# A change to a kernel

A Trainium2 kernel in raw Bass. Each change is traced through the code before it is run; then its result is given, and at the end why.

## The inputs

The reference program's inputs, by name, type and shape:

~~~text
x: float32 [8, 100, 256]
ctx_512: float32 [8, 361, 128]
L0_attn_Wk: float32 [256, 256]
L0_attn_bk: float32 [256]
L0_attn_Wv: float32 [256, 1024]
L0_attn_bv: float32 [1024]
L0_attn_Wf: float32 [1024, 256]
L0_attn_bf: float32 [256]
L0_xattn_Wq: float32 [256, 256]
L0_xattn_bq: float32 [256]
L0_xattn_Wk: float32 [128, 256]
L0_xattn_bk: float32 [256]
L0_xattn_Wv: float32 [128, 256]
L0_xattn_bv: float32 [256]
L0_ffn_W_shared: float32 [256, 256]
L0_ffn_b_shared: float32 [256]
L0_ffn_W_experts: float32 [8, 256, 256]
L0_ffn_b_experts: float32 [8, 256]
L0_ffn_W_router: float32 [8, 256]
L0_ffn_b_router: float32 [8]
L1_attn_w_qkv: float32 [768, 256]
L1_attn_w_proj: float32 [256, 256]
L1_attn_b_proj: float32 [256]
L1_xattn_Wq: float32 [256, 256]
L1_xattn_bq: float32 [256]
L1_xattn_Wk: float32 [128, 256]
L1_xattn_bk: float32 [256]
L1_xattn_Wv: float32 [128, 256]
L1_xattn_bv: float32 [256]
L1_xattn_Wo: float32 [256, 256]
L1_xattn_bo: float32 [256]
L1_ffn_centroids: float32 [8, 256]
L1_ffn_routing_bias: float32 [8]
L1_ffn_Wfc_r: float32 [8, 1024, 256]
L1_ffn_Wproj_r: float32 [8, 256, 1024]
L1_ffn_Wfc_sh: float32 [2, 1024, 256]
L1_ffn_Wproj_sh: float32 [2, 256, 1024]
L2_attn_w_qkv: float32 [256, 768]
L2_attn_b_qkv: float32 [768]
L2_attn_w_proj: float32 [256, 256]
L2_attn_b_proj: float32 [256]
L2_xattn_Wq: float32 [256, 1024]
L2_xattn_Wk: float32 [128, 1024]
L2_xattn_Wv: float32 [128, 1024]
L2_xattn_Wo: float32 [1024, 256]
L2_xattn_bo: float32 [256]
L2_ffn_w1_w: float32 [1024, 256]
L2_ffn_w1_s: float32 [1024]
L2_ffn_w2_w: float32 [1024, 256]
L2_ffn_w2_s: float32 [1024]
L2_ffn_h1_w: float32 [1024, 1024]
L2_ffn_h1_s: float32 [1024]
L2_ffn_h2_w: float32 [1024, 1024]
L2_ffn_h2_s: float32 [1024]
L2_ffn_w3_w: float32 [256, 1024]
L2_ffn_w3_s: float32 [256]
L3_attn_Wq: float32 [256, 256]
L3_attn_Wk: float32 [256, 64]
L3_attn_Wv: float32 [256, 64]
L3_attn_Wo: float32 [256, 256]
L3_xattn_Wq: float32 [256, 256]
L3_xattn_Wkv: float32 [512, 128]
L3_xattn_Wo: float32 [256, 256]
L3_ffn_gru_w_ih: float32 [3072, 256]
L3_ffn_gru_w_hh: float32 [3072, 1024]
L3_ffn_expr_w: float32 [1024, 256]
L3_ffn_ctx_w: float32 [1024, 256]
L3_ffn_ctx_b: float32 [1024]
L3_ffn_gate_w: float32 [8, 512, 256]
L3_ffn_up_w: float32 [8, 512, 256]
L3_ffn_down_w: float32 [8, 256, 512]
L3_ffn_shared_gate_w: float32 [512, 256]
L3_ffn_shared_up_w: float32 [512, 256]
L3_ffn_shared_down_w: float32 [256, 512]
~~~

## The kernel

This version passes the check below. Parts that the changes do not touch are left out, as marked.

~~~python
from contextlib import ExitStack, contextmanager
import numpy as np
import concourse.bass as bass
from concourse import mybir
F32 = mybir.dt.float32
I32 = mybir.dt.int32
ACT = mybir.ActivationFunctionType
ALU = mybir.AluOpType
AX = mybir.AxisListType.X
B, S, D, E = 8, 100, 256, 8
T = B * S
P = 128
C = D // P
NK, KR, KC = 361, 121, 3
NKP = KR * KC
CTX = 128
H = 16
HD = D // H
F1, E1 = 1024, 10
F2 = 1024
# ... lines 21 to 26 stand in the diff
    at, where = 0, {}
    for name, n in items:
        where[name] = (at, n)
        at += n
    return where, at
CONST, CONST_N = packing(("ident", P), ("rank", E), ("causal", S), ("window", S), ("cos", S), ("sin", S), ("m1", 4), ("m4", 4), ("ones", P),
# ... lines 33 to 51 left out
AT_FW = 34300
AT_WORK2 = 38396
ARENA = 42750
assert WA_N <= AT_WORK and WB_N + WC_N <= AT_WORK
LAP_A = dict(d_evac=20, a_evac=44, s_exp=12, xn=6, gate_d=2, gate_e=1, turn=1, p_ready=10, gelu=1, o_ready=1)
LAP_B = dict(d_evac=14, a_evac=32, s_exp=10, xn=2, p_ready=10)
LAP_C = dict(d_evac=10, a_evac=30, s_exp=10, xn=2, p_ready=10, rotated=2)
LAP_F1 = dict(d_evac=8, a_evac=16)
LAP_F3 = dict(d_evac=16, a_evac=8)
for per in (LAP_A, LAP_B, LAP_C, LAP_F1, LAP_F3):
    per.update(d_full=per["d_evac"], a_full=per["a_evac"])
    if "s_exp" in per:
        per.update(s_full=per["s_exp"], s_max=per["s_exp"])
class Count:
    def __init__(self, eng, sems):
        self.eng, self.sems = eng, sems
        self.before, self.now = dict(d_evac=2, a_evac=2, s_exp=2), {}
        self.lap, self.per, self.parity = None, {}, {"d": 0, "a": 0, "s": 0}
    def add(self, key, n=1):
        self.now[key] = self.now.get(key, 0) + n
        return self.now[key]
    def got(self, key):
        return self.now.get(key, 0)
    def value(self, key, n):
        value = self.before.get(key, 0) + n
        assert value > 0, (key, value)
        if self.lap is not None and self.per.get(key, 0):
            return self.lap * self.per[key] + value
        return value
    def wait(self, key, n):
        self.eng.wait_ge(self.sems[key], self.value(key, n))
    def next(self, key, n=1):
        self.wait(key, self.add(key, n))
    @contextmanager
    def laps(self, laps, per):
        for key, n in self.now.items():
            self.before[key] = self.before.get(key, 0) + n
        self.now, self.per = {}, per
        with self.eng.Fori(0, laps) as lap:
            self.lap = lap
            yield lap
        wrong = {key: n for key, n in self.now.items() if per.get(key) != n}
        assert not wrong, (wrong, self.now)
        for key, n in per.items():
            self.before[key] = self.before.get(key, 0) + laps * n
        self.now, self.lap, self.per = {}, None, {}
def build(nc, dram, out):
    with ExitStack() as ctx:
        def sb(name, shape):
            return ctx.enter_context(nc.sbuf_tensor(name, shape, F32))
        def scratch(name, shape):
            return nc.dram_tensor(name, shape, F32, kind="Internal").ap()
        X = sb("X", [S, B * D])
        XN = sb("XN", [S, B * D])
        XNT = sb("XNT", [P, C, T])
        ctx_now = sb("ctx_now", [CTX, NKP])
        const = sb("const_sb", [P, CONST_N])
        arena = sb("arena", [P, ARENA])
        stats = sb("stats", [S, B, 8])
        rstd = sb("rstd", [S, 2 * B])
        gates = sb("gates", [S, E1, B])
# ... lines 113 to 116 left out
        cent = sb("cent", [P, C * E])
        bq4 = sb("bq4", [P, 32])
        rbias = sb("rbias", [S, E])
        sums = sb("sums", [S, H])
        rsum = sb("rsum", [S, H])
        ntop = sb("ntop", [S, 16])
# ... lines 123 to 128 stand in the diff
            if len(dims) == 1:
                a = a.rearrange("p (k n) -> p k n", k=dims[0])
            return a
        def cst(name):
            at, n = CONST[name]
            return const[:, at:at + n]
        ident, ones, ones8 = cst("ident"), cst("ones"), cst("ones8")[0:1, :]
# ... lines 136 to 142 left out
        xn = work(D)[0:S]
# ... lines 144 to 152 left out
        assert at <= AT_FW, at
        at = AT_WORK2
# ... lines 155 to 157 left out
        assert at <= ARENA, at
        h0T = arena[:, AT_WORK:AT_WORK + 6400].rearrange("p (f t) -> p f t", f=8)
        h1T = arena[:, AT_WORK + 6400:AT_WORK + 12800].rearrange("p (f t) -> p f t", f=8)
        fc = arena[:, AT_FW:AT_FW + 2048].rearrange("p (k f) -> p k f", k=2)
        pj = arena[:, AT_FW + 2048:AT_FW + 4096].rearrange("p (f d) -> p f d", f=8)
        w2 = arena[:, AT_FW + 2048:AT_FW + 4096].rearrange("p (k f) -> p k f", k=2)
        slots = [arena[:, 1024 * i:1024 * (i + 1)].rearrange("p (k o) -> p k o", k=8) for i in range(4)]
        w3 = arena[:, 4096:6144].rearrange("p (f d) -> p f d", f=8)
        w3s = arena[:, 6144:6400]
        s2 = arena[:, 6400:6432].rearrange("p (m f) -> p m f", m=4)
        y2 = arena[:, 6656:6656 + 2 * D].rearrange("p (i d) -> p i d", i=2)
# ... lines 169 to 176 stand in the diff
            a = arena[:, g0:g0 + n]
# ... lines 178 to 194 stand in the diff
        prod = arena[0:S, 5120:5120 + G]
        dots = arena[0:S, 6144:6144 + 3 * B * E].rearrange("p (q b e) -> p q b e", q=3, b=B)
        gram = arena[0:S, 6400:6400 + 512].rearrange("p (b q) -> p b q", b=B)
        gsq = arena[0:S, 6912:6912 + 512].rearrange("p (b q) -> p b q", b=B)
        pen = arena[0:S, 7424:7424 + 16]
        h3 = arena[:, 8192:8192 + 3200].rearrange("p (f t) -> p f t", f=4)
# ... lines 201 to 208 stand in the diff
            "o_turn", "l_out")
        sem = {name: ctx.enter_context(nc.semaphore(name)) for name in names}
        block = ctx.enter_context(nc.Block())
        RING = {"d": 4, "a": 6}
        MARK = {}
        def narrow(hh):
# ... lines 215 to 218 left out
        WHOLE = [[[(0, [(0, P, 0, 0), (0, P, 1, 1)])]]]
# ... lines 220 to 237 left out
        @block.tensor
        def _(pe):
            n = Count(pe, sem)
            def open_unit(ring):
                n.wait(ring + "_evac", n.got(ring + "_evac") - 1)
                bank = RING[ring] + n.parity[ring]
                n.parity[ring] ^= 1
                return banks[:, bank, :], n.add(ring + "_evac")
            def evacuated(ring, unit=None):
                n.wait(ring + "_evac", n.got(ring + "_evac") if unit is None else unit)
            def full(ring, last):
                last.then_inc(sem[ring + "_full"], 1)
            def turn_rows(ring, src, chunks):
                u, k = open_unit(ring)
                for c in range(chunks):
                    last = nc.tensor.transpose(u[:, c * S:(c + 1) * S], src[:, c * P:(c + 1) * P], ident[0:S, 0:S])
                full(ring, last)
                return k
            def features(ring, w, lo, hi):
                u, k = open_unit(ring)
                for i, c in enumerate(range(lo, hi)):
                    for kk in range(C):
# ... lines 260 to 273 left out
            def context_keys(w, chunks, rings):
                for c in range(chunks):
                    ring = rings[c % len(rings)]
                    u, _ = open_unit(ring)
                    full(ring, nc.tensor.matmul(u[:, 0:NK], w[:, c * P:(c + 1) * P], ctx_now[:, 0:NK], start=True, stop=True))
            def context_values(w, width, bias, rings):
# ... lines 280 to 282 left out
                for i in range(0, len(pieces), per):
                    ring = rings[i // per % len(rings)]
                    u, _ = open_unit(ring)
# ... lines 286 to 292 left out
            def scores(unit, keys):
                n.wait("s_exp", n.got("s_exp") - 1)
# ... lines 295 to 304 left out
            def attention(units, keys, w):
# ... lines 306 to 309 left out
                for g in range(len(units) + 1):
                    if g + 2 < len(units):
                        slots_.append(scores(units[g + 2], keys)[0])
                    if g > 0:
                        unit = units[g - 1]
                        _, _, opens, completes = outputs_of(units, g - 1, 0, w)
                        evacuated("a", turned_unit)
                        if opens:
                            ob, _ = open_unit("d")
                        for m in range(len(unit[0])):
                            for c in range(chunks):
                                for i, bank in enumerate(unit):
                                    hh = bank[m][0]
                                    r, col, _, _ = outputs_of(units, g - 1, hh, w)
                                    last = nc.tensor.matmul(ob[r:r + w, col * S:(col + 1) * S], v[0:step, c, hh * w:(hh + 1) * w],
                                                            pT[0:step, i, m * chunks + c, :], start=c == 0, stop=c == chunks - 1,
                                                            skip_group_check=True)
# ... lines 327 to 355 left out
            def free_bank(ring):
                n.wait(ring + "_evac", n.got(ring + "_evac") - 1)
# ... lines 358 to 364 left out
            with n.laps(B, LAP_A) as lap:
# ... lines 366 to 393 left out
                slot, _ = scores(WHOLE[0], S)
# ... lines 395 to 405 left out
                pe.wait_ge(sem["turn"], 16 * lap + 16)
# ... lines 407 to 430 left out
            def router_rows(w):
                u, _ = open_unit("d")
# ... lines 433 to 468 left out
            for f in range(8):
                for half in range(2):
                    all_features("a", [(fc[:, kk, f * P:(f + 1) * P], XNT[:, kk, :]) for kk in range(C)], half)
                    all_features("d", [(w2[:, kk, f * P:(f + 1) * P], XNT[:, kk, :]) for kk in range(C)], half)
            evacuated("d")
            MARK["slots"] = []
            for i in range(16):
                source = h0T if i < 8 else h1T
                if i == 8:
                    evacuated("a")
                pe.wait_ge(sem["l_s%d" % (i % 4)], 16 * (i // 4 + 1))
                for half in range(2):
                    k = all_features("a", [(slots[i % 4][:, kk, :], source[:, kk, :]) for kk in range(8)], half)
                MARK["slots"].append(n.value("a_evac", k))
            evacuated("a")
            pe.wait_ge(sem["l_w3"], 32)
            down(h0T, w3, 8)
            with n.laps(B, LAP_C) as lap:
# ... lines 487 to 491 left out
                n.next("rotated", 2)
                attention(SELF, S, 32)
                out_rows(4, wc("wo", 4), None)
                normed()
                features("a", wc("x_wq", C), 0, 4)
                pe.wait_ge(sem["l_ctx"], 16 * lap + 16 * (2 * B + 1))
                context_keys(wc("x_wk"), 4, "da")
                context_values(wc("x_wv"), 512, None, "a")
# ... lines 500 to 505 stand in the diff
            for j in range(4):
                for kk in range(C):
                    nc.tensor.matmul(u[32 * j:32 * j + 32, 0:256], mean[:, kk, :], cw[:, kk, 256 * j:256 * j + 256],
                                     start=kk == 0, stop=False, skip_group_check=True)
# ... lines 510 to 557 stand in the diff
                for j in range(2):
                    tokens("a", [(XNT[:, kk, b * S:(b + 1) * S], ew[:, kk, 512 * j:512 * j + 512]) for kk in range(C)], 512)
            pe.wait_ge(sem["pen_in"], 1)
            u, k = open_unit("d")
            full("d", nc.tensor.matmul(u[0:S, 0:1], ones[0:S, 0:S], pen[:, 8:9], start=True, stop=True))
            MARK["F3"] = {key: n.value(key, n.got(key)) for key in ("d_evac", "a_evac")}
            with n.laps(E3, LAP_F3) as e:
                pe.wait_ge(sem["l_gu"], 16 * e + 16)
                for f in range(4):
                    for half in range(2):
                        all_features("a", [(gu3[:, 0, kk, f * P:(f + 1) * P], XNT[:, kk, :]) for kk in range(C)], half)
                        all_features("d", [(gu3[:, 1, kk, f * P:(f + 1) * P], XNT[:, kk, :]) for kk in range(C)], half)
                evacuated("d")
                pe.wait_ge(sem["l_dn"], 16 * e + 16)
                down(h3, dn3, 4)
        @block.scalar
        def _(act):
            n = Count(act, sem)
            def take():
                n.next("a_full")
                bank = RING["a"] + n.parity["a"]
                n.parity["a"] ^= 1
                n.add("a_evac")
                return banks[:, bank, :]
            def evac(dst, rows, cols, func=ACT.Copy, scale=1.0):
                nc.scalar.activation(dst, like(dst, take()[0:rows, 0:cols]), func, scale=scale).then_inc(sem["a_evac"], 1)
            def queries(src, mask):
                for j in range(4):
                    last = nc.scalar.activation(flat(qT, 4 * j, 4 * j + 4), src[:, 0:4 * S], ACT.Copy, scale=cst(mask)[:, j:j + 1])
# ... lines 587 to 589 left out
            def exps(unit, keys, at):
# ... lines 591 to 593 left out
                for i, bank in enumerate(unit):
                    for m in range(len(bank)):
                        col = len(bank) * i + m
                        last = nc.scalar.activation(probs_of(slot, i, keys)[:, m * keys:(m + 1) * keys],
                                                    banks[0:S, 2 * slot + i, m * keys:(m + 1) * keys], ACT.Exp,
# ... lines 599 to 624 left out
            with n.laps(B, LAP_A) as lap:
                evac(flat(xnT, 0, 2), P, 2 * S)
                queries(take(), "m1").then_inc(sem["a_evac"], 1)
# ... lines 628 to 631 left out
                nc.scalar.activation(flat(oT, 0, 8), flat(oT, 0, 8), ACT.Gelu).then_inc(sem["gelu"], 1)
                evac(flat(xnT, 0, 2), P, 2 * S)
                for c in range(C):
                    u = take()
                    nc.scalar.activation(kT[:, c, :], u[:, 0:NK], ACT.Identity, bias=wa("x_bk")[:, c:c + 1]
                                         ).then_inc(sem["a_evac"], 1)
# ... lines 638 to 640 left out
                n.wait("gate_d", n.add("gate_d"))
                nc.scalar.activation(small[:, 12, 0:1, 0], small[:, 11, 0:1, 0], ACT.Exp).then_inc(sem["gate_e"], 1)
# ... lines 643 to 653 left out
                for c in (1, 3):
                    u = take()
                    nc.scalar.activation(kT[:, c, :], u[:, 0:NK], ACT.Identity, bias=wa("y_bk")[:, c:c + 1]
                                         ).then_inc(sem["a_evac"], 1)
                values(512)
                attention(CROSS, NK)
            def turned_all():
                for b in range(B):
                    evac(XNT[:, :, b * S:(b + 1) * S], P, 2 * S)
            turned_all()
            act.wait_ge(sem["raw"], 1)
            nc.scalar.activation(small[:, 0:2], small[:, 14:16], ACT.Sigmoid).then_inc(sem["raw"], 1)
            n.wait("gate_d", n.add("gate_d"))
            nc.scalar.activation(small[:, 12, :, 0], small[:, 11, :, 0], ACT.Exp).then_inc(sem["gate_e"], 1)
            n.add("gate_e")
            n.add("d_evac")
            with n.laps(E1, LAP_F1):
                for f in range(8):
                    for half in range(2):
                        evac(h0T[:, f, half * HALF:(half + 1) * HALF], P, HALF, ACT.Gelu)
            with n.laps(B, LAP_B):
                evac(flat(xnT, 0, 2), P, 2 * S)
                evac(v[0:S, 0, 0:512], S, 512)
                attention(SELF, S)
                evac(flat(xnT, 0, 2), P, 2 * S)
                evac(flat(qT, 0, 4), P, 4 * S, scale=0.125)
                for c in (1, 3, 5, 7):
                    evac(kT[:, c, :], P, NK)
# ... lines 682 to 685 left out
            for f in range(8):
                for half in range(2):
                    if 2 * f + half >= 2:
                        n.wait("d_evac", 2 * f + half - 1)
                    u = take()
                    nc.scalar.activation(silu2[:, half, :], u[:, 0:HALF], ACT.Silu, scale=s2[:, 0, f:f + 1]
                                         ).then_inc(sem["a_evac"], 1)
            for i in range(16):
                dst = h1T if i < 8 else h0T
                for half in range(2):
                    u = take()
                    nc.scalar.activation(dst[:, i % 8, half * HALF:(half + 1) * HALF], u[:, 0:HALF], ACT.Gelu,
                                         scale=s2[:, 2 + i // 8, i % 8:i % 8 + 1]).then_inc(sem["a_evac"], 1)
            n.add("d_evac", 16 + 8)
            with n.laps(B, LAP_C):
                evac(flat(xnT, 0, 2), P, 2 * S)
                for j in (0, D):
                    evac(v[0:S, 0, j:j + D], S, D)
                attention(SELF, S)
                evac(flat(xnT, 0, 2), P, 2 * S)
                queries(take(), "m4").then_inc(sem["a_evac"], 1)
                for c in (1, 3):
                    evac(kT[:, c, :], P, NK)
# ... lines 709 to 723 stand in the diff
                for j in range(2):
                    evac(ex[:, 512 * j:512 * j + 512], S, 512)
            for i, norms in enumerate((dots[:, 0:2], small[:, 7])):
                act.wait_ge(sem["root_in"], i + 1)
                nc.scalar.activation(norms, norms, ACT.Sqrt).then_inc(sem["root_out"], 1)
            n.wait("gate_d", n.add("gate_d"))
            nc.scalar.activation(small[:, 12, :, 0], small[:, 11, :, 0], ACT.Exp).then_inc(sem["gate_e"], 1)
            n.add("gate_e")
            n.add("d_evac")
            with n.laps(E3, LAP_F3):
                for i in range(8):
                    n.wait("d_evac", i - 1)
                    u = take()
                    nc.scalar.activation(silu3[:, i % 2, :], u[:, 0:HALF], ACT.Silu).then_inc(sem["a_evac"], 1)
        @block.vector
        def _(dve):
            n = Count(dve, sem)
            steps = [0]
            def step(ins):
                steps[0] += 1
                ins.then_inc(sem["v_step"], 1)
                dve.wait_ge(sem["v_step"], steps[0])
# ... lines 746 to 748 left out
            def signal(key, by=1):
                signals[0] += 1
                nc.vector.memset(idle[:, signals[0]:signals[0] + 1], 0.0).then_inc(sem[key], by)
            @contextmanager
            def laps(count, per):
                dve.sem_clear(sem["v_step"])
                steps[0] = 0
                with n.laps(count, per) as lap:
                    yield lap
                    settle()
                    dve.sem_clear(sem["v_step"])
                    steps[0] = 0
            def take():
                n.next("d_full")
                bank = RING["d"] + n.parity["d"]
                n.parity["d"] ^= 1
                n.add("d_evac")
                return banks[:, bank, :]
            def emptied(last):
                last.then_inc(sem["d_evac"], 1)
            def own():
                n.wait("d_evac", n.got("d_evac"))
            def kernel_rows(u, chunks, width=S):
                return u[:, 0:chunks * width].rearrange("p (k s) -> p k s", k=chunks)
            def evac(dst, rows, cols):
                emptied(nc.vector.tensor_copy(dst, like(dst, take()[0:rows, 0:cols])))
# ... lines 775 to 796 left out
            def norm():
# ... lines 798 to 800 left out
                nc.vector.tensor_scalar(xn, xb, stats[:, 0, 6:7], rstd[:, 0:1], ALU.subtract, ALU.mult
                                        ).then_inc(sem["xn"], 1)
# ... lines 803 to 818 left out
            def normalize(g, unit, keys, slot):
# ... lines 820 to 830 left out
                last.then_inc(sem["p_ready"], 1)
# ... lines 832 to 851 left out
            def top_two(nb, value, score, gate, ready):
# ... lines 853 to 867 left out
                nc.vector.tensor_tensor(col(11), col(10), col(7), ALU.subtract).then_inc(sem["gate_d"], 1)
# ... lines 869 to 876 left out
            nc.vector.memset(gate_row[:, :], 1.0).then_inc(sem["d_evac"], 2)
            step(nc.vector.memset(probs_x[:, :, :, :], 0.0))
            nc.vector.memset(small[:, :, :, :], 0.0).then_inc(sem["a_evac"], 2)
            dve.wait_ge(sem["l_x"], 16)
# ... lines 881 to 885 left out
            with laps(B, LAP_A) as lap:
# ... lines 887 to 891 left out
                nc.vector.memset(idle[:, 1:2], 0.0).then_inc(sem["o_ready"], 1)
                n.wait("xn", n.got("xn"))
# ... lines 894 to 907 left out
                def ready(last):
                    last.then_inc(sem["gate_d"], 1)
# ... lines 910 to 926 left out
                nc.vector.tensor_scalar(probs_s[:, slot, 0, 0:S], probs_s[:, slot, 0, 0:S], rsum[:, 0:1], None, ALU.mult
                                        ).then_inc(sem["xn"], 1)
# ... lines 929 to 939 left out
            def norm_all():
# ... lines 941 to 950 left out
                last.then_inc(sem["xn"], 1)
# ... lines 952 to 960 left out
            raw = u[0:S, 0:B * E].rearrange("p (b e) -> p b e", b=B)
            step(nc.vector.tensor_copy(small[:, 14], raw))
            emptied(nc.vector.tensor_tensor(small[:, 15], raw, rbias[:, :].unsqueeze(1).to_broadcast([S, B, E]), ALU.add))
            n.wait("d_evac", n.got("d_evac"))
            nc.vector.memset(gates[:, E:E1, :], 1.0).then_inc(sem["raw"], 1)
            dve.wait_ge(sem["raw"], 2)
# ... lines 967 to 981 left out
            with laps(B, LAP_B) as lap:
# ... lines 983 to 997 left out
                step(nc.vector.tensor_copy(X[:, bass.ds(lap * D, D)], xb))
# ... lines 999 to 1001 left out
            for f in range(8):
                for half in range(2):
                    n.next("a_evac")
                    emptied(nc.vector.scalar_tensor_tensor(h0T[:, f, half * HALF:(half + 1) * HALF], take()[:, 0:HALF],
                                                           s2[:, 1, f:f + 1], silu2[:, half, :], ALU.mult, ALU.mult))
            n.add("a_evac", 32)
            dve.wait_ge(sem["l_w3"], 32)
            for b in range(B):
                xs = X[:, b * D:(b + 1) * D]
                emptied(nc.vector.tensor_tensor(y2[0:S, b % 2, :], take()[0:S, 0:D], w3s[0:S, :], ALU.mult))
                own()
                step(nc.vector.tensor_tensor(xs, xs, y2[0:S, b % 2, :], ALU.add))
            def rotated(dst, cos, sin):
                for name, t in ((cos, rope_t), (sin, rope_u)):
                    emptied(nc.vector.tensor_tensor(t, kernel_rows(take(), 4), cst(name).unsqueeze(1).to_broadcast([P, 4, S]),
                                                    ALU.mult))
                own()
# ... lines 1019 to 1024 left out
                last.then_inc(sem["rotated"], 1)
                n.next("rotated")
            with laps(B, LAP_C) as lap:
                step(nc.vector.tensor_copy(xb, X[:, bass.ds(lap * D, D)]))
                norm()
                rotated(None, "cos", "sin")
                rotated(kT[:, 0:4, 0:S], "cos", "sin")
# ... lines 1032 to 1034 left out
                for c in (0, 2):
                    evac(kT[:, c, :], P, NK)
# ... lines 1037 to 1039 left out
                step(nc.vector.tensor_copy(X[:, bass.ds(lap * D, D)], xb))
            phase_over()
            norm_all()
            step(nc.vector.memset(mean[:, :, :], 0.0))
            n.wait("a_evac", n.got("a_evac"))
            for kk in range(C):
# ... lines 1046 to 1083 stand in the diff
            eight = lambda a: a.rearrange("p (e d) -> p e d", d=ED)
            dve.wait_ge(sem["h_turned"], 2 * S + 2)
            for b in range(B):
                dve.wait_ge(sem["l_R%d" % (b % 2)], 16 * (b // 2 + 1))
                rb = R[:, b % 2, :]
                step(nc.vector.tensor_tensor(prod, rb, rb, ALU.mult))
# ... lines 1090 to 1095 left out
                n.wait("a_evac", n.add("a_evac", 2))
# ... lines 1097 to 1103 left out
            signal("root_in")
            dve.wait_ge(sem["root_out"], 1)
# ... lines 1106 to 1123 left out
            nc.vector.tensor_reduce(t7, g3, AX, ALU.add).then_inc(sem["root_in"], 1)
            dve.wait_ge(sem["root_out"], 2)
# ... lines 1126 to 1131 left out
            emptied(nc.vector.tensor_scalar(pen[:, 9:10], take()[0:S, 0:1], 1.0 / T, 1.0, ALU.mult, ALU.add))
            own()
            step(nc.vector.tensor_scalar(t(0), t(6), pen[:, 9:10], None, ALU.mult))
            step(nc.vector.tensor_copy(t(1), t(0)))
            top_two(B, small[:, 0], small[:, 1], gates[:, 0:E, :].rearrange("p e b -> p b e"), step)
            phase_over()
            with laps(E3, LAP_F3) as e:
                experts(e)
                for f in range(4):
                    for half in range(2):
                        n.next("a_evac")
                        emptied(nc.vector.tensor_tensor(h3[:, f, half * HALF:(half + 1) * HALF], take()[:, 0:HALF],
                                                        silu3[:, half, :], ALU.mult))
# ... lines 1145 to 1165 stand in the diff
                sp.dma_start(dst, dram[name]).then_inc(sem[s], n)
            load(const[:, :], "const", "l_const")
            sp.dma_start(X[:, :].rearrange("s (b d) -> s b d", b=B), dram["x"].rearrange("b s d -> s b d")).then_inc(sem["l_x"], 16)
            load(arena[:, AT_WA:AT_WA + WA_N], "WA", "l_wa")
            ctxs = dram["ctxT"].rearrange("(b p) k -> b p k", b=B)
            n = Count(sp, sem)
            def context(lap, first):
                sp.dma_start(ctx_now[:, :], ctxs[bass.ds(lap, 1)].rearrange("o p k -> (o p) k")).then_inc(sem["l_ctx"], 16)
            sp.dma_start(cent[:, :], dram["centroids"]).then_inc(sem["l_rb"], 16)
            sp.dma_start(rbias[:, :], dram["routing_bias"].partition_broadcast(S)).then_inc(sem["l_rb"], 16)
            turned_rows = turned.rearrange("b (c p s) -> b p c s", c=C, p=P)
            turned_back = turned.rearrange("b (s d) -> b s d", s=S)
            with n.laps(B, LAP_A) as lap:
                n.wait("s_exp", 0)
                context(lap, 0)
                n.wait("a_evac", MARK["turn"])
                sp.dma_start(turned_rows[bass.ds(lap, 1)].rearrange("o p c s -> (o p) c s"), oT[:, 0:2, :]).then_inc(sem["o_turn"], 16)
                sp.wait_ge(sem["o_turn"], 16 * lap + 16)
                sp.dma_start(o[:, 0:D], turned_back[bass.ds(lap, 1)].rearrange("o s d -> (o s) d")).then_inc(sem["turn"], 16)
            sp.wait_ge(sem["phase"], 1)
            load(arena[:, AT_WB:AT_WB + WB_N], "WB", "l_wb")
            load(arena[:, AT_WC:AT_WC + WC_N], "WC", "l_wc")
            fcs = dram["fc"].rearrange("(e p) n -> e p n", e=E1)
            pjs = dram["pj"].rearrange("(e p) n -> e p n", e=E1)
            with sp.Fori(0, E1) as e:
                sp.wait_ge(sem["a_evac"], e * LAP_F1["a_evac"] + MARK["F1"]["a_evac"])
                sp.dma_start(arena[:, AT_FW:AT_FW + 2048], fcs[bass.ds(e, 1)].rearrange("o p n -> (o p) n")).then_inc(sem["l_fc"], 16)
                sp.wait_ge(sem["d_evac"], e * LAP_F1["d_evac"] + MARK["F1"]["d_evac"])
                sp.dma_start(arena[:, AT_FW + 2048:AT_FW + 4096], pjs[bass.ds(e, 1)].rearrange("o p n -> (o p) n")).then_inc(sem["l_pj"], 16)
            sp.wait_ge(sem["phase"], 2)
            load(arena[:, AT_FW:AT_FW + 2048], "w1", "l_w2")
            load(arena[:, AT_FW + 2048:AT_FW + 4096], "w2", "l_w2")
            with sp.Fori(0, B) as lap:
                sp.wait_ge(sem["s_exp"], lap * LAP_B["s_exp"] + n.before["s_exp"])
                context(lap, B)
            sp.wait_ge(sem["phase"], 3)
            load(arena[:, 6400:6432], "s2", "l_w2")
            load(arena[:, 4096:6144], "w3", "l_w3")
            sp.dma_start(w3s[0:S, :], dram["w3s"].partition_broadcast(S)).then_inc(sem["l_w3"], 16)
            hh_ = dram["hh"].rearrange("(i p) n -> i p n", i=16)
            for i in range(16):
                if i >= 4:
                    sp.wait_ge(sem["a_evac"], MARK["slots"][i - 4])
                sp.dma_start(arena[:, 1024 * (i % 4):1024 * (i % 4) + 1024], hh_[i]).then_inc(sem["l_s%d" % (i % 4)], 16)
            with sp.Fori(0, B) as lap:
# ... lines 1211 to 1227 stand in the diff
            sp.wait_ge(sem["l_h1"], 64 * (S // 2 + 1))
            for b in range(B):
                if b >= 2:
                    sp.wait_ge(sem["R_used"], b - 1)
                sp.dma_start(R[:, b % 2, :], history[b]).then_inc(sem["l_R%d" % (b % 2)], 16)
            gus = dram["gu"].rearrange("(e p) n -> e p n", e=E3)
            dns = dram["dn"].rearrange("(e p) n -> e p n", e=E3)
            with sp.Fori(0, E3) as e:
                sp.wait_ge(sem["a_evac"], e * LAP_F3["a_evac"] + MARK["F3"]["a_evac"])
                sp.wait_ge(sem["d_evac"], e * LAP_F3["d_evac"] + MARK["F3"]["d_evac"] - 8)
                sp.dma_start(arena[:, AT_FW:AT_FW + 2048], gus[bass.ds(e, 1)].rearrange("o p n -> (o p) n")).then_inc(sem["l_gu"], 16)
                sp.wait_ge(sem["d_evac"], e * LAP_F3["d_evac"] + MARK["F3"]["d_evac"])
                sp.dma_start(arena[:, AT_FW + 2048:AT_FW + 3072], dns[bass.ds(e, 1)].rearrange("o p n -> (o p) n")).then_inc(sem["l_dn"], 16)
            sp.wait_ge(sem["phase"], 6)
# ... lines 1242 to 1251 left out
def columns(bias):
    return np.ascontiguousarray(bias.reshape(-1, P).T)
def pack(where, total, parts):
    out = np.zeros((P, total), np.float32)
    for name, (at, m) in where.items():
        a = parts[name]
        a = a.reshape(1, -1) if a.ndim == 1 else a
        assert a.shape[1] == m, (name, a.shape, m)
        out[:a.shape[0], at:at + m] = a
    return out
def constants():
# ... lines 1263 to 1272 left out
    return dict(
        ident=np.eye(P, dtype=np.float32), rank=np.tile(E - np.arange(E, dtype=np.float32), (P, 1)),
# ... lines 1275 to 1278 left out
def layouts(a):
# ... lines 1280 to 1322 left out
    return dict(
# ... lines 1324 to 1331 left out
        whh=g(t("gru_w_hh")), wih=g(t("gru_w_ih")), ctx_w=rows_first(t("ctx_w").T), ctx_b=t("ctx_b")[None],
        ew=rows_first(t("expr_w").T), gu=np.concatenate(gate_up, 0),
        dn=stack(list(t("down_w")) + [t("shared_down_w")]))
def kernel(**inputs):
# ... lines 1336 to 1339 left out
    dram = {name: nc.dram_tensor(name, m.shape, F32, kind="ExternalInput").ap() for name, m in arrays.items()}
# ... lines 1341 to 1343 left out
~~~

## The check

Each version is built for the chip and then run in the instruction-level simulator with its race detector on. The run must end, and the outputs must be finite and agree with the reference within bounds. A version can fail by a data race, a semaphore race, a deadlock, NaN or inf, wrong values, a read of memory that it has not written, or a refusal by the build. The simulator fills memory that was never written with NaN and refuses most reads of bytes that still belong to an earlier tile.

## Change 1, to the kernel above

~~~diff
--- before.py
+++ after.py
@@ -21,6 +21,7 @@
 F3, E3 = 512, 9
 G, ED = 1024, 128
 HALF = T // 2
+TILES = -(-T // P)
 EPS = 1e-5
 MASKED = -1e30
 def packing(*items):
@@ -123,6 +124,7 @@
         banks = ctx.enter_context(nc.psum_tensor("banks", [P, 8, 512], F32))
         turned = scratch("turned", (B, D * S))
         history = scratch("history", (B, S, G))
+        xw = scratch("xw", (T, 3 * G))
         def cut(pack, base, name, *dims):
             at, n = pack[name]
             a = arena[:, base + at:base + at + n]
@@ -169,8 +171,7 @@
         silu2 = arena[:, AT_WORK2:AT_WORK2 + 800].rearrange("p (r t) -> p r t", r=2)
         gu3 = arena[:, AT_FW:AT_FW + 2048].rearrange("p (u k f) -> p u k f", u=2, k=2)
         dn3 = arena[:, AT_FW + 2048:AT_FW + 3072].rearrange("p (f d) -> p f d", f=4)
-        whh = arena[:, 0:24576].rearrange("p (k j n) -> p k j n", k=8, j=4)
-        wih = arena[:, 24576:30720].rearrange("p (k j n) -> p k j n", k=2, j=4)
+        whh = arena[:, 0:24576].rearrange("p (u j g n) -> p u j g n", u=8, j=4, g=3)
         g0 = 30720
         def gru(n):
             nonlocal g0
@@ -178,17 +179,21 @@
             g0 += n
             return a
         h = gru(512).rearrange("p (i n) -> p i n", i=2)
-        hT = gru(256).rearrange("p (c q) -> p c q", c=2)
-        xt = gru(128).rearrange("p (i k q) -> p i k q", i=2, k=2)
-        rz = gru(512)
+        hT = gru(512).rearrange("p (i n) -> p i n", i=2)
+        pre = gru(512).rearrange("p (c n) -> p c n", c=2)
+        rz = gru(512).rearrange("p (c n) -> p c n", c=2)
         omz = gru(256)
         zh = gru(256)
         cand = gru(256)
         t1 = gru(256)
         mean = gru(64).rearrange("p (k q) -> p k q", k=2)
+        warm = gru(8)
+        xin = gru(2 * 768).rearrange("p (i g n) -> p i g n", i=2, g=3)
+        xw_out = gru(2 * 3072).rearrange("p (i n) -> p i n", i=2)
         cb = gru(1024)
-        assert g0 <= AT_FW, g0
-        cw = arena[:, AT_WORK2:AT_WORK2 + 2048].rearrange("p (k g) -> p k g", k=2)
+        assert g0 <= ARENA, g0
+        cw = xw_out[:, 1, 0:2048].rearrange("p (k g) -> p k g", k=2)
+        wih_flat = arena[:, 24576:30720].rearrange("p (k n) -> p k n", k=2)
         ew = arena[:, 0:2048].rearrange("p (k g) -> p k g", k=2)
         R = arena[0:S, 2048:2048 + 2 * G].rearrange("p (i g) -> p i g", i=2)
         ex = arena[0:S, 4096:4096 + G]
@@ -201,8 +206,8 @@
         silu3 = arena[:, 12288:12288 + 800].rearrange("p (r t) -> p r t", r=2)
         names = (
             "d_full", "d_evac", "a_full", "a_evac", "s_full", "s_max", "s_exp",
-            "xn", "p_ready", "gelu", "o_ready", "rotated", "root_in", "root_out", "gate_d", "gate_e", "turn", "v_step", "a_step", "silu", "xt_zero", "phase", "raw",
-            "rz_full", "n_full", "x_used", "x_slice", "rz_done", "n_in", "n_done", "h_new", "h_turned", "h_back",
+            "xn", "p_ready", "gelu", "o_ready", "rotated", "root_in", "root_out", "gate_d", "gate_e", "turn", "v_step", "a_step", "silu", "phase", "raw",
+            "gates0", "gates1", "pre", "rz_done", "n_in", "n_done", "h_new", "h_turned", "xw0", "xw1", "l_x0", "l_x1", "l_whh",
             "pen_in", "R_used", "zeroed",
             "l_const", "l_x", "l_ctx", "l_wa", "l_wb", "l_wc", "l_fc", "l_pj", "l_rb", "l_w2", "l_s0", "l_s1",
             "l_s2", "l_s3", "l_w3", "l_gru", "l_cw", "l_h0", "l_h1", "l_gu", "l_dn", "l_ew", "l_R0", "l_R1",
@@ -500,6 +505,18 @@
                 attention(CROSS, NK, 32)
                 out_rows(4, wc("x_wo", 4), None)
             turn_all()
+            def input_gates(i):
+                rows = min(P, T - i * P)
+                for q in range(6):
+                    ring = "ad"[q % 2]
+                    u, k = open_unit(ring)
+                    for kk in range(C):
+                        last = nc.tensor.matmul(u[0:rows, :], XNT[:, kk, i * P:i * P + rows], wih_flat[:, kk, 512 * q:512 * q + 512],
+                                                start=kk == 0, stop=kk == C - 1)
+                    full(ring, last)
+            MARK["xw"] = {key: n.value(key, n.got(key)) for key in ("d_evac", "a_evac")}
+            pe.wait_ge(sem["l_gru"], 16)
+            input_gates(0)
             pe.wait_ge(sem["l_cw"], 32)
             pe.wait_ge(sem["zeroed"], 1)
             u, k = open_unit("d")
@@ -510,48 +527,27 @@
                 last = nc.tensor.matmul(u[32 * j:32 * j + 32, 0:256], ones8, cb[0:1, 256 * j:256 * j + 256],
                                         start=False, stop=True, skip_group_check=True)
             full("d", last)
-            def turn_half(i, c):
-                nc.tensor.transpose(banks[:, 4 + c, 0:P], h[:, i, c * P:(c + 1) * P], ident[:, :]).then_inc(sem["h_back"], 1)
-            def x_gates(i):
-                for kk in range(C):
+            for i in range(1, TILES):
+                input_gates(i)
+            evacuated("a")
+            evacuated("d")
+            def gates(i, c, blocks, opens=False):
+                for ub in blocks:
                     for j in range(4):
-                        nc.tensor.matmul(banks[32 * j:32 * j + 32, i, :], xt[:, i, kk, :], wih[:, kk, j, 0:512],
-                                         start=kk == 0, stop=False, skip_group_check=True)
-            def x_candidate(i):
-                for kk in range(C):
-                    for j in range(4):
-                        last = nc.tensor.matmul(banks[32 * j:32 * j + 32, 2 + i, 256:512], xt[:, i, kk, :], wih[:, kk, j, 512:768],
-                                                start=kk == 0, stop=False, skip_group_check=True)
-                last.then_inc(sem["x_used"], 1)
-            pe.wait_ge(sem["l_gru"], 32)
-            pe.wait_ge(sem["x_slice"], 1)
-            x_gates(0)
-            x_candidate(0)
-            pe.wait_ge(sem["h_new"], 2)
-            for c in range(2):
-                turn_half(1, c)
-            halves = [kk for c in range(2) for kk in range(c, 8, 2)]
+                        last = nc.tensor.matmul(banks[32 * j:32 * j + 32, 2 * c + i, 0:384].rearrange("p (g n) -> p g n", g=3),
+                                                hT[:, 1 - i, 32 * ub:32 * ub + 32], whh[:, ub, j, :, c * P:(c + 1) * P],
+                                                start=opens and ub == blocks[0], stop=ub == 7, skip_group_check=True)
+                return last
+            pe.wait_ge(sem["l_whh"], 16 * 32)
             with pe.Fori(0, S // 2) as t:
                 for i in range(2):
-                    for kk in halves:
-                        if kk < 2:
-                            pe.wait_ge(sem["h_turned"], 4 * t + 2 * i + kk + 1)
-                        for j in range(4):
-                            last = nc.tensor.matmul(banks[32 * j:32 * j + 32, i, :], hT[:, kk % 2, 32 * (kk // 2):32 * (kk // 2) + 32],
-                                                    whh[:, kk, j, 0:512], start=False, stop=kk == 7, skip_group_check=True)
-                    last.then_inc(sem["rz_full"], 1)
-                    for kk in range(8):
-                        for j in range(4):
-                            last = nc.tensor.matmul(banks[32 * j:32 * j + 32, 2 + i, 0:256], hT[:, kk % 2, 32 * (kk // 2):32 * (kk // 2) + 32],
-                                                    whh[:, kk, j, 512:768], start=False, stop=kk == 7, skip_group_check=True)
-                    last.then_inc(sem["n_full"], 1)
-                    pe.wait_ge(sem["x_slice"], 2 * t + i + 2)
-                    x_gates(1 - i)
-                    pe.wait_ge(sem["h_new"], 4 * t + 2 * i + 3)
-                    turn_half(i, 0)
-                    x_candidate(1 - i)
-                    pe.wait_ge(sem["h_new"], 4 * t + 2 * i + 4)
-                    turn_half(i, 1)
+                    pe.wait_ge(sem["h_turned"], 4 * t + 2 * i + 1)
+                    gates(i, 0, (0, 1, 2, 3), opens=True)
+                    gates(i, 1, (0, 1), opens=True)
+                    pe.wait_ge(sem["h_turned"], 4 * t + 2 * i + 2)
+                    gates(i, 0, (4, 5, 6, 7)).then_inc(sem["gates0"], 1)
+                    gates(i, 1, (2, 3))
+                    gates(i, 1, (4, 5, 6, 7)).then_inc(sem["gates1"], 1)
             pe.wait_ge(sem["l_ew"], 16)
             pe.wait_ge(sem["h_turned"], 2 * S + 2)
             for b in range(B):
@@ -709,15 +705,24 @@
                 values(512)
                 attention(CROSS, NK)
             turned_all()
-            n.add("d_evac")
+            for i in range(TILES):
+                rows = min(P, T - i * P)
+                for q in (0, 2, 4):
+                    if i >= 2 and q == 0:
+                        act.wait_ge(sem["xw%d" % (i % 2)], 16 * (i // 2))
+                    evac(xw_out[0:rows, i % 2, 512 * q:512 * q + 512], rows, 512)
+            n.add("d_evac", 1 + 3 * TILES)
+            nc.scalar.preload_act_table(ACT.Sigmoid)
             with act.Fori(0, S // 2) as t:
                 for i in range(2):
-                    act.wait_ge(sem["rz_full"], 2 * t + i + 1)
-                    act.wait_ge(sem["h_new"], 4 * t + 2 * i + 2)
-                    nc.scalar.activation(rz[:, :], banks[:, i, :], ACT.Sigmoid).then_inc(sem["rz_done"], 1)
                     for c in range(2):
-                        act.wait_ge(sem["n_in"], 4 * t + 2 * i + c + 1)
-                        nc.scalar.activation(cand[:, c * P:(c + 1) * P], t1[:, c * P:(c + 1) * P], ACT.Tanh).then_inc(sem["n_done"], 1)
+                        k = 2 * i + c + 1
+                        us = slice(c * P, (c + 1) * P)
+                        act.wait_ge(sem["pre"], 4 * t + k)
+                        nc.scalar.activation(rz[:, c, :], pre[:, c, :], ACT.Sigmoid).then_inc(sem["rz_done"], 1)
+                        nc.scalar.activation(omz[:, us], pre[:, c, P:2 * P], ACT.Sigmoid, scale=-1.0)
+                        act.wait_ge(sem["n_in"], 4 * t + k)
+                        nc.scalar.activation(cand[:, us], t1[:, us], ACT.Tanh).then_inc(sem["n_done"], 1)
             for b in range(B):
                 if b:
                     act.wait_ge(sem["R_used"], b)
@@ -1046,38 +1051,47 @@
                 last = nc.vector.tensor_reduce(mean[:, kk, 0:B], XNT[:, kk, :].rearrange("p (b s) -> p b s", b=B), AX, ALU.add)
             step(last)
             nc.vector.tensor_scalar(mean[:, :, :], mean[:, :, :], 1.0 / S, None, ALU.mult).then_inc(sem["zeroed"], 1)
-            emptied(nc.vector.tensor_copy(h[:, 1, :], take()[:, 0:256]))
-            own()
-            signal("h_new", 2)
-            for i in range(2):
-                signal("l_h%d" % i, 64)
-            def keep_half(c):
-                nc.vector.tensor_copy(hT[:, c, :], banks[:, 4 + c, 0:P]).then_inc(sem["h_turned"], 1)
+            for i in range(TILES):
+                rows = min(P, T - i * P)
+                for q in (1, 3, 5):
+                    if i >= 2 and q == 1:
+                        dve.wait_ge(sem["xw%d" % (i % 2)], 16 * (i // 2))
+                    evac(xw_out[0:rows, i % 2, 512 * q:512 * q + 512], rows, 512)
+                if i == 0:
+                    emptied(nc.vector.tensor_copy(h[:, 1, :], take()[:, 0:256]))
+                    own()
+                    step(nc.vector.memset(xin[:, :, :, :], 0.0))
+                    signal("h_new", 2)
+                    for j in range(2):
+                        signal("l_h%d" % j, 64)
+            n.add("a_evac", 3 * TILES)
             for c in range(2):
-                dve.wait_ge(sem["h_back"], c + 1)
-                keep_half(c)
+                nc.vector.transpose(hT[:, 1, c * P:(c + 1) * P], h[:, 1, c * P:(c + 1) * P]).then_inc(sem["h_turned"], 1)
             dve.sem_clear(sem["v_step"])
             steps[0] = 0
             with dve.Fori(0, S // 2) as t:
                 for i in range(2):
-                    dve.wait_ge(sem["rz_done"], 2 * t + i + 1)
-                    step(nc.vector.tensor_tensor(zh[:, :], rz[:, 256:512], h[:, 1 - i, :], ALU.mult))
-                    step(nc.vector.tensor_scalar(omz[:, :], rz[:, 256:512], -1.0, 1.0, ALU.mult, ALU.add))
-                    dve.wait_ge(sem["n_full"], 2 * t + i + 1)
-                    us = [slice(c * P, (c + 1) * P) for c in range(2)]
                     for c in range(2):
-                        step(nc.vector.tensor_tensor(t1[:, us[c]], rz[:, us[c]], banks[:, 2 + i, us[c]], ALU.mult))
-                        nc.vector.tensor_tensor(t1[:, us[c]], t1[:, us[c]], banks[:, 2 + i, D + c * P:D + (c + 1) * P], ALU.add
-                                                ).then_inc(sem["n_in"], 1)
-                    for c in range(2):
-                        dve.wait_ge(sem["n_done"], 4 * t + 2 * i + c + 1)
-                        step(nc.vector.tensor_tensor(cand[:, us[c]], cand[:, us[c]], omz[:, us[c]], ALU.mult))
+                        k = 2 * i + c + 1
+                        us = slice(c * P, (c + 1) * P)
+                        hn = banks[:, 2 * c + i, 2 * P:3 * P]
+                        dve.wait_ge(sem["gates%d" % c], 2 * t + i + 1)
+                        if c == 0:
+                            dve.wait_ge(sem["l_x%d" % i], 64 * t + 64)
+                        nc.vector.tensor_tensor(pre[:, c, :].rearrange("p (g n) -> p g n", g=2),
+                                                banks[:, 2 * c + i, 0:2 * P].rearrange("p (g n) -> p g n", g=2),
+                                                xin[:, i, 0:2, us], ALU.add).then_inc(sem["pre"], 1)
+                        dve.wait_ge(sem["rz_done"], 4 * t + k)
+                        step(nc.vector.tensor_tensor(t1[:, us], rz[:, c, 0:P], hn, ALU.mult))
+                        nc.vector.tensor_tensor(t1[:, us], t1[:, us], xin[:, i, 2, us], ALU.add).then_inc(sem["n_in"], 1)
+                        step(nc.vector.tensor_tensor(zh[:, us], rz[:, c, P:2 * P], h[:, 1 - i, us], ALU.mult))
+                        dve.wait_ge(sem["n_done"], 4 * t + k)
+                        step(nc.vector.tensor_tensor(cand[:, us], cand[:, us], omz[:, us], ALU.mult))
                         if c == 0:
                             dve.wait_ge(sem["l_h%d" % i], 64 * t + 64)
-                        nc.vector.tensor_tensor(h[:, i, us[c]], cand[:, us[c]], zh[:, us[c]], ALU.add).then_inc(sem["h_new"], 1)
-                    for c in range(2):
-                        dve.wait_ge(sem["h_back"], 4 * t + 2 * i + c + 3)
-                        keep_half(c)
+                        nc.vector.tensor_tensor(h[:, i, us], cand[:, us], zh[:, us], ALU.add).then_inc(sem["h_new"], 1)
+                        dve.wait_ge(sem["h_new"], 4 * t + k + 2)
+                        nc.vector.transpose(hT[:, i, us], h[:, i, us]).then_inc(sem["h_turned"], 1)
                 settle()
                 dve.sem_clear(sem["v_step"])
                 steps[0] = 0
@@ -1145,21 +1159,6 @@
                 weighted()
                 own()
             phase_over()
-        @block.gpsimd
-        def _(pool):
-            pool.wait_ge(sem["zeroed"], 1)
-            nc.gpsimd.memset(xt[:, :, :, :], 0.0).then_inc(sem["xt_zero"], 1)
-            pool.wait_ge(sem["xt_zero"], 1)
-            by_s = XNT[:, :, :].rearrange("p k (b s) -> p k b s", b=B)
-            nc.gpsimd.tensor_copy(xt[:, 0, :, 0:B], by_s[:, :, :, 0]).then_inc(sem["x_slice"], 1)
-            nc.gpsimd.tensor_copy(xt[:, 1, :, 0:B], by_s[:, :, :, 1]).then_inc(sem["x_slice"], 1)
-            with pool.Fori(0, S // 2 - 1) as t:
-                for i in range(2):
-                    pool.wait_ge(sem["x_used"], 2 * t + i + 1)
-                    nc.gpsimd.tensor_copy(xt[:, i, :, 0:B], by_s[:, :, :, bass.ds(2 * t + i + 2, 1)].rearrange("p k b s -> p k (b s)")
-                                          ).then_inc(sem["x_slice"], 1)
-            pool.wait_ge(sem["x_used"], S - 1)
-            nc.gpsimd.tensor_copy(xt[:, 0, :, 0:B], by_s[:, :, :, S - 1]).then_inc(sem["x_slice"], 1)
         @block.sync
         def _(sp):
             def load(dst, name, s, n=16):
@@ -1211,17 +1210,42 @@
                 sp.wait_ge(sem["s_exp"], lap * LAP_C["s_exp"] + n.before["s_exp"] + B * LAP_B["s_exp"])
                 context(lap, 2 * B)
             sp.wait_ge(sem["phase"], 4)
-            load(arena[:, 0:24576], "whh", "l_gru")
             load(arena[:, 24576:30720], "wih", "l_gru")
-            load(arena[:, AT_WORK2:AT_WORK2 + 2048], "ctx_w", "l_cw")
+            load(xw_out[:, 1, 0:2048], "ctx_w", "l_cw")
             load(cb[0:1, :], "ctx_b", "l_cw")
+            whh_rows = dram["whh"].rearrange("(v q) (j c n) -> v q j c n", v=4, c=2, n=3072)
+            for j in range(4):
+                for c in range(2):
+                    for v in range(4):
+                        ub = 4 * c + v
+                        sp.dma_start(arena[32 * j:32 * j + 32, 3072 * ub:3072 * ub + 3072], whh_rows[v, :, j, c, :]
+                                     ).then_inc(sem["l_whh"], 16)
+            for i in range(TILES):
+                rows = min(P, T - i * P)
+                sp.wait_ge(sem["a_evac"], MARK["xw"]["a_evac"] + 3 * i + 3)
+                sp.wait_ge(sem["d_evac"], MARK["xw"]["d_evac"] + 3 * i + 3 + (i > 0))
+                sp.dma_start(xw[i * P:i * P + rows, :], xw_out[0:rows, i % 2, :]).then_inc(sem["xw%d" % (i % 2)], 16)
+            sp.wait_ge(sem["xw0"], 16 * 4)
+            sp.wait_ge(sem["xw1"], 16 * 3)
             by_group = history.rearrange("b s (j u) -> s j b u", j=4)
-            with sp.Fori(0, S // 2) as t:
+            x_rows = xw.rearrange("(b s) (j g u) -> s j b g u", b=B, j=4, g=3)
+            for i in range(2):
+                for j in range(4):
+                    sp.dma_start(xin[32 * j:32 * j + B, i], x_rows[i, j]).then_inc(sem["l_x%d" % i], 16)
+            with sp.Fori(0, S // 2 - 1) as t:
                 for i in range(2):
+                    sp.wait_ge(sem["n_in"], 4 * t + 2 * i + 2)
+                    for j in range(4):
+                        sp.dma_start(xin[32 * j:32 * j + B, i], x_rows[bass.ds(2 * t + 2 + i, 1), j].rearrange("o b g u -> (o b) g u")
+                                     ).then_inc(sem["l_x%d" % i], 16)
                     sp.wait_ge(sem["h_new"], 4 * t + 2 * i + 4)
                     for j in range(4):
                         sp.dma_start(by_group[bass.ds(2 * t + i, 1), j].rearrange("o b u -> (o b) u"), h[32 * j:32 * j + B, i, :]
                                      ).then_inc(sem["l_h%d" % i], 16)
+            for i in range(2):
+                sp.wait_ge(sem["h_new"], 2 * S - 2 + 2 * i + 2)
+                for j in range(4):
+                    sp.dma_start(by_group[S - 2 + i, j], h[32 * j:32 * j + B, i, :]).then_inc(sem["l_h%d" % i], 16)
             sp.wait_ge(sem["h_turned"], 2 * S + 2)
             load(arena[:, 0:2048], "ew", "l_ew")
             sp.wait_ge(sem["l_h0"], 64 * (S // 2 + 1))
~~~

### Trace

1. Hunks in order.
- `TILES = 7` and DRAM scratch `xw` (800 x 3072).
- Arena re-cut: `whh` becomes (u j g n), `hT`, `pre`, `rz` re-shaped, `warm`, `xin`, `xw_out` new, `cb` and `cw` moved, `wih_flat` aliases the `wih` columns.
- Semaphores swapped: `gates0/1`, `pre`, `xw0/1`, `l_x0/1`, `l_whh` in; the `x_slice` family out.
- PE: `input_gates` on both rings, `gates` on banks 0..3.
- ACT: even `xw_out` pieces, table preload, per-half sigmoids.
- DVE: odd pieces, `xin` memset, new recurrence, 32x32 transposes.
- GpSimd block removed.
- SP: 32 `whh` loads, `xw` stores, `xin` loads, history stores, two peeled.

2. Space. From 30720: `h`, `hT`, `pre`, `rz` take 2048; `omz`, `zh`, `cand`, `t1` 1024 (33792); `mean` 64, `warm` 8 (33864); `xin` 1536 (35400); `xw_out` 6144 (41544); `cb` 1024 gives 42568, against 42750: 728 bytes spare per partition. `warm` has no printed reader.

3. Does the re-cut overlay live data? `wih`, `ctx_w`, `ctx_b` and `whh` are loaded after `phase` 4. PE's `l_gru` wait holds back every `xw_out` write and the `xin` memset behind that. `mean` at 33792 lies below `AT_FW`, and DVE clears it after the LAP_C results reached it through `d_full`. What `norm_all` uses as scratch is left out; the printed lines show no conflict.

4. Does `input_gates(0)` read XNT too early? `open_unit("a")` waits for `got - 1`, so seven of the eight turned batches are in place. Tile 0 reads columns 0..127, batches 0 and 1. At q=2 the wait covers all eight, before tile 1 reads 128..255. Tile 6 has 32 rows, 768..799. That closes.

5. Ring counts. PE opens three "a" and three "d" units per tile, with the context unit on "d" after tile 0. ACT takes q=0,2,4; DVE takes q=1,3,5, then the `h` copy at i=0. SP asks `a_evac` +3 and `d_evac` +3 for tile 0; +6 and +7 for tile 1; +21 and +22 for tile 6, the `(i > 0)` being the context unit. ACT's `n.add("d_evac", 1 + 3 * TILES)` and DVE's `n.add("a_evac", 3 * TILES)` agree: 22 and 21.

6. Slot reuse of `xw_out`: tile 2 waits `xw0` >= 16, tile 3 `xw1` >= 16, tile 6 `xw0` >= 48. Each store follows both engines' evacuations, hence both waits, so two stores on one semaphore are not in flight together. The end waits are 64 (tiles 0,2,4,6) and 48 (1,3,5). Does tile 1 overwrite `cw` while it is read? The context matmuls precede `input_gates(1)` on PE, and the Trainium skill says matmuls complete in program order; the `full` of tile 1 therefore covers them.

7. Layout of the weights. The old code pairs `whh[:, kk]` with `hT[:, kk % 2, 32*(kk//2)...]`, so row q of block k is unit 128k+q. The new source index k=2j+c, row 32v+q, is unit 256j+128c+32v+q, put at partition 32j+q, block ub=4c+v. Block-wise transpose gives `hT[32j+q, 32ub+b]` = `h[32j+b, 32ub+q]`, unit 256j+32ub+q: the same unit. The Trainium skill describes the Vector transpose as a grid of independently transposed 32x32 blocks, which is exactly what this needs. Each 3072 run is (j, g, n) = 4x3x256, as the old 4x768. `l_whh` gets 32 x 16 = 512, the awaited value.

8. PSUM groups. `gates(i, c, ...)` writes bank 2c+i, columns 0..383, 1536 bytes. `start` is set at ub 0 once for each j, and j is its own 32-partition quadrant, so clears stay apart. Trip t=0,i=0: banks 0 and 2; i=1: banks 1 and 3. While DVE reads bank 2 (c=1,i=0), PE can open only banks 1 and 3. PE returns to bank 0 at t=1 after `h_turned` >= 5, which DVE gives after it has read banks 0 and 2 of t=0. No conflict.

9. Recurrence counts. `h_turned` starts at 2. At t=0,i=0 PE needs 1, then 2; at t=25,i=1 103, then 104; at t=49,i=1 199, then 200, and the total reaches 202 = 2S+2. `pre`, `rz_done`, `n_in`, `n_done` run to 4t+k, k=1..4; `gates0/1` to 2t+i+1, last 100. `h_new` starts at 2, and `4 * t + k + 2` is 3 on the first half, reached by that half's own write, so the transpose reads completed data.

10. Is `omz` ready when DVE multiplies? Its activation carries no increment, but the following Tanh's `n_done` does, on the same ACT queue, which the Trainium skill calls strict FIFO. Its next rewrite needs a later `pre`, behind DVE's `step`. `pre`, `rz`, `cand` and `t1` are reused by that handshake too. Is `hT[:, i]` overwritten while PE reads it? Its reader is the previous step's matmuls, ahead of the current `gates0` that DVE awaited.

11. Input and history traffic. `l_x` gets 4 x 16 = 64 per slice; DVE awaits 64t+64. The refill waits `n_in` >= 4t+2i+2, the c=1 addition, the last reader of that slice. The loop has 49 trips, loading up to 2*48+3 = 99. Stores cover 0..97, then 98 and 99 with `h_new` 200 and 202. `l_h` is primed at 64 and ends at 64*51, the later wait. SP's refill wait for a step never depends on a later store, so no cycle forms.

12. Initialisation and legality. `xin` is wholly zeroed, with `step`, before SP's loads, which wait for tile 6's `d_evac`. Spare partitions (32j+8 and up) thus stay finite, and `h[:, 1]` is copied over all 128 partitions. Each DVE instruction has one PSUM input at most. Removing GpSimd also removes every printed waiter on its semaphores. The local function `gates` hides the tile `gates` in the PE body, where no printed line uses the tile. Whether `preload_act_table` has further conditions, the Trainium skill does not say.

13. Weighing: no printed count, address or order fails. The riskiest new access is the DVE transpose into `hT` beside PE's split reads; it is closed by `dve.wait_ge(sem["gates%d" % c], 2 * t + i + 1)` for reuse and by `h_turned` for reading. The remaining doubt is in omitted scratch lines and the preload call. The forecast is a pass.

Verdict before the run: it passes the check (chance of passing: 82 in 100).

### Result

The version passed the check. It also gave the right result on a Trainium2 chip.

## Why change 1 passed

A near version failed with a data race:

~~~text
RaceCondition: Single-core race (core 0)
READ(arena) without proper synchronization with prior op WRITE(arena) which is Activation instruction #2552, but this READ is only synchronized with Activation instructions through #2551.
Prior Instruction I-4005 : ACT Activation wait:S[a_full]>=1102 out=[dt.float32@arena_set+4096:[[42750, 100], [1, 512]]] in=[dt.float32@banks_set+3584:[[4096, 100], [1, 512]], 0, 1, 0] func=ActivationFunctionType.Copy  update:S[a_evac]++1
[cut]
~~~

From that version to this one:

~~~diff
--- before.py
+++ after.py
@@ -1065,4 +1065,5 @@
                     for j in range(2):
                         signal("l_h%d" % j, 64)
+            n.add("a_evac", 3 * TILES)
             for c in range(2):
                 nc.vector.transpose(hT[:, 1, c * P:(c + 1) * P], h[:, 1, c * P:(c + 1) * P]).then_inc(sem["h_turned"], 1)
~~~

The easiest place to break was the Vector engine's private count of `a_evac`. ACT's new loop adds three evacuations for each of seven tiles, 21 increments that the Vector engine never waits for one by one. `n.add("a_evac", 3 * TILES)` puts them into its `Count`, so the later `n.wait("a_evac", n.add("a_evac", 2))` in the batch loop asks for the two `ex` pieces of that batch.

The near version lacks only that line. Its wait is 21 short, and the eight batches ask for at most 16 past the old base, so all eight waits are already met by the `xw_out` pieces. The message fits: the unsynchronised write is an ACT Copy to `arena_set+4096`, 100 partitions by 512, which is `ex[:, 0:512]`. The reader's name is cut; it is likely a Vector read of `ex` in a left-out line, ordered with ACT only through #2551, likely the last Tanh that `n_done` covers.

The rule comes from the code and the message: `wait_ge` on a running count protects only if every earlier increment is counted. The kernel before the change needed no such line, because its printed recurrence made no `a_evac` increments. That the race harms a chip run: not run.

The trace in hindsight. Step 5 decided it: it set `n.add("a_evac", 3 * TILES)` at 21 against three "a" pieces for seven tiles. It stopped there and did not follow the count to the `ex` wait, where the line matters; step 13 named the transpose as riskiest instead. One step overstates: step 3, "every `xw_out` write" held back by `l_gru`; SP's `load(xw_out[:, 1, 0:2048], "ctx_w", "l_cw")` also writes there, held only by `phase` 4. Step 1 slips in one word: it lists `pre` among the re-shaped tiles, but the diff adds `pre` as a new one. The other counts recompute: 42568, 512, 202, 64*51. Step 3 rested on left-out `norm_all` scratch and step 12 left `preload_act_table` open; the pass in the simulator and the right result on the chip settle both for this version.

To carry over. When a change adds increments to a semaphore that other engines track by private running counts, check that each engine adds them before its next wait on it, and follow that wait to the buffer it guards.
